# A change to a kernel

A Trainium2 kernel in raw Bass. Each change is traced through the code before it is run; then its result is given, and at the end why.

## The inputs

From the reference program:

~~~python
kernel_name = 'mk_gnn_preln_d4_gnn_r8_5c6352'
~~~

The reference program's inputs, by name, type and shape:

~~~text
x: float32 [3750, 256]
src: int32 [63750]
dst: int32 [63750]
edge_attr_64: float32 [63750, 64]
edge_type_8: int32 [63750]
L0_gnn_conv_weights: float32 [8, 4, 256, 64]
L0_gnn_attn_l: float32 [8, 4, 64]
L0_gnn_attn_r: float32 [8, 4, 64]
L0_gnn_h_bias: float32 [256]
L1_gnn_W: float32 [256, 10]
L1_gnn_bias: float32 [10]
L1_gnn_cluster_emb: float32 [10, 256]
L2_gnn_eps: float32 []
L2_gnn_ee_w1: float32 [64, 256]
L2_gnn_ee_b1: float32 [256]
L2_gnn_ee_w2: float32 [256, 256]
L2_gnn_ee_b2: float32 [256]
L2_gnn_w1: float32 [256, 1024]
L2_gnn_b1: float32 [1024]
L2_gnn_g1: float32 [1024]
L2_gnn_be1: float32 [1024]
L2_gnn_w2: float32 [1024, 1024]
L2_gnn_b2: float32 [1024]
L2_gnn_g2: float32 [1024]
L2_gnn_be2: float32 [1024]
L2_gnn_w3: float32 [1024, 256]
L2_gnn_b3: float32 [256]
L2_gnn_bn_g: float32 [256]
L2_gnn_bn_b: float32 [256]
L3_gnn_gamma: float32 [256]
L3_gnn_beta: float32 [256]
L3_gnn_W_l: float32 [256, 256]
L3_gnn_b_l: float32 [256]
L3_gnn_W_r: float32 [256, 256]
~~~

## The kernel

This version passes the check below. Parts that the changes do not touch are left out, as marked.

~~~python
from contextlib import ExitStack
import concourse.bass as bass
from concourse import mybir
P = 128
F32 = mybir.dt.float32
BF16 = mybir.dt.bfloat16
I32 = mybir.dt.int32
ALU = mybir.AluOpType
ACT = mybir.ActivationFunctionType
AX = mybir.AxisListType.X
DVE = mybir.EngineType.DVE
PE = mybir.EngineType.PE
BIG = 1e30
LN_EPS = 1e-5
class Steps:
    def __init__(self, eng, sem):
        self.eng, self.sem, self.n, self.u, self.per = eng, sem, 0, None, 0
    def __call__(self, ins):
        self.n += 1
        ins.then_inc(self.sem, 1)
        self.eng.wait_ge(self.sem, self.n if self.u is None else self.u * self.per + self.n)
# ... lines 22 to 26 left out
def gnn(nc, x, src, dst, edge_attr, edge_type, conv_w, attn_l, attn_r, h_bias, gcn_w, gcn_b, cluster,
# ... lines 28 to 31 left out
    R, H, _, DH = conv_w.shape
    RH = R * H
    K = gcn_w.shape[1]
    HID = w1.shape[1]
    ED = edge_attr.shape[1]
# ... lines 37 to 42 left out
    T = LB * LT
    IT = T // 10
    IL = IT // 2
# ... lines 46 to 49 left out
    RW = D + H
    NB = 20
    NS = T // NB
    HB_ = H * NB
# ... lines 54 to 59 left out
    NE = T // 4
# ... lines 61 to 64 left out
    key_d = nc.dram_tensor("key_d", (T * P,), F32).ap()
    xb_d = nc.dram_tensor("xb_d", (NPAD, D), F32).ap()
    with ExitStack() as ctx:
        def sb(name, shape, dt=F32):
            return ctx.enter_context(nc.sbuf_tensor(name, shape, dt))
        def sem(name):
            return ctx.enter_context(nc.semaphore(name))
        PS = ctx.enter_context(nc.psum_tensor("PS", [P, 8, 512], F32))
        X = sb("X", [P, NT, D])
        SUMS = sb("SUMS", [P, 5, AW])
        SL = sb("SL", [P, 10, D])
        OHB = sb("OHB", [P, 1280])
        AL = sb("AL", [P, 2048])
        BG = sb("BG", [P, 15872])
        DREL = sb("DREL", [P, T + 5])
        IDXST = sb("IDXST", [P, T], I32)
        IDXS = sb("IDXS", [P, T], I32)
        BASE = sb("BASE", [1, T], I32)
        VAL = sb("VAL", [P, T], BF16)
        IDENT = sb("IDENT", [P, P])
        IOTA = sb("IOTA", [P, P])
        IOTP = sb("IOTP", [P, 2])
        EPSC = sb("EPSC", [P, 1])
        W1A = sb("W1A", [ED + 1, D])
        EW2 = sb("EW2", [P, 2, D])
        GW = sb("GW", [P, 2, K])
        CE = sb("CE", [K, D])
        CW = sb("CW", [P, K])
        GB = sb("GB", [P, K])
        STAT = sb("STAT", [P, 2, 12])
        XST = sb("XST", [P, NT, 6])
        MV = sb("MV", [P, NT, 2])
        RS = sb("RS", [P, NT])
        NBI = sb("NBI", [P, NT])
        DG = sb("DG", [P, NT])
        COL = sb("COL", [P, 16])
        COL8 = sb("COL8", [P, 4, KH])
        SM = sb("SM", [P, 2, 8])
        YM = sb("YM", [P, 2, 8])
# ... lines 104 to 109 stand in the diff
        B2C, B1C, CSUM, CB2, SC2 = COL[:, 0:2], COL[:, 2:4], COL[:, 4:6], COL[:, 6:8], COL[:, 8:9]
        ACF = ACC.rearrange("p a n -> p (a n)")
        HSF = HS.rearrange("p a n -> p (a n)")
        XF = X[:, :, :].rearrange("p t n -> p (t n)")
        SLF = SL[:, :, :].rearrange("p a n -> p (a n)")
        WALL = ACF[:, 0:4096].rearrange("p (c n) -> p c n", c=2)
        ATT = ACF[:, 4096:8192].rearrange("p (i n) -> p i n", i=2)
        STAGE = ACF[:, 4096:4096 + 2 * R * RW].rearrange("p (i r n) -> p i r n", i=2, r=R)
        D80 = ACF[0:HB_, 8256:8256 + NS * P].bitcast(I32).rearrange("p (b e) -> p b e", e=P)
        TF, STF = (HSF[0:LT, 5280 + 512 * i:5792 + 512 * i] for i in range(2))
        RELQ = HSF[0:LT, 6304:6560].bitcast(BF16)
        KFR, KBR, JNR = (HSF[0:1, 5280 + 264 * i:5544 + 264 * i].bitcast(BF16)[:, 0:NS * (NB + 1)]
                         .rearrange("o (b k) -> o b k", b=NS) for i in range(3))
        DI, SI, TI = (SLF[0:LT, 512 * i:512 * i + 512].bitcast(I32) for i in range(3))
        DF, SF = (SLF[0:LT, 1536 + 512 * i:2048 + 512 * i] for i in range(2))
        RELF = SLF[0:LT, 0:512]
        TM = HSF[:, 0:T * R].rearrange("p (t r) -> p t r", r=R)
        OHT = HSF[:, 4000:5280].bitcast(BF16).rearrange("p (h q e) -> p h q e", h=2, q=2)
        ELS = HSF[:, 6560:6560 + NT * RH].rearrange("p (t r) -> p t r", r=RH)
        CONT = SLF[0:HB_, 0:1614].bitcast(BF16)[:, 0:NS * (P + 1)].rearrange("p (b e) -> p b e", b=NS)
        HB = SLF[:, 1664:1664 + D]
        EXT = SLF[:, 1920:1920 + 2 * NB * (H + 1)].rearrange("p (i k c) -> p i k c", i=2, k=NB)
        SEL = SLF[0:HB_, 2120:2504].rearrange("p (c n) -> p c n", c=3)
        ET = XF[:, 0:HB_]
        FS, MX, GX = (XF[0:HB_, 128 + P * i:256 + P * i] for i in range(3))
        ARG, EXS = XF[0:HB_, 512:513 + P], XF[0:HB_, 704:705 + P]
        SFR, SBR, KF4, KB4 = (XF[0:1, 896 + 128 * i:896 + 128 * i + H * (NB + 1)] for i in range(4))
        CFB = XF[0:1, 1408:1408 + 2 * HB_].rearrange("o (i n) -> o i n", i=2)
        FOLLOWS, FOLLOWED, JOINS = (XF[0:1, 1600 + 264 * i:1864 + 264 * i].bitcast(BF16)[:, 0:NS * (NB + 1)]
                                    .rearrange("o (b k) -> o b k", b=NS) for i in range(3))
        SOFT_TILES = 10
# ... lines 141 to 147 stand in the diff
        SOON = CT * IT
        CB = 20
        LEAD = 85
# ... lines 151 to 159 stand in the diff
        SA = BG[:, 2 * NPAD:15872]
        RB = [v.bitcast(BF16).rearrange("p (h e) -> p h e", h=2) for v in (SA[:, 6144:6784], SA[:, 7296:7936])]
        QR = SA[0:1, 6784:6784 + T].bitcast(I32)
        TMP = OHB[:, 0:10 * RH].rearrange("p (h n) -> p h n", h=2)
        ER = SA[:, 2048:2048 + NT * RH]
        ERB = SA[:, 3200:3200 + (NT + 1) * 3 * RH // 2].bitcast(BF16)
        AW_ = SA[:, 3072:3200].rearrange("p (c n) -> p c n", c=2)
        JR, WR, KR, LR = (BG[0:1, 512 * i:512 * i + T + 1] for i in range(4))
        HTR = BG[:, 15360:15872].rearrange("p (i c n) -> p i c n", i=2, c=2)
        HT1 = BG[:, 0:NT * D].rearrange("p (i c n) -> p i c n", i=NT, c=2)
# ... lines 170 to 178 stand in the diff
        OWN3 = BG[0:LT, 11344:11344 + LB * K3 // 2].bitcast(BF16).rearrange("p (b a k) -> p b a k", b=LB, a=3)
        TILE0 = BG[0:LT, 11404:11404 + NT]
        ZOWN = BG[:, 11464:11464 + NT * K].rearrange("p (t k) -> p t k", k=K)
        YS = BG[:, 12300:12300 + NT * K3 // 2].bitcast(BF16).rearrange("p (t a k) -> p t a k", a=3, k=K)
        Y = BG[:, 12800:12800 + NT * K].rearrange("p (t k) -> p t k", k=K)
        Z = BG[:, 13100:13100 + NT * K].rearrange("p (t k) -> p t k", k=K)
        ZM = BG[:, 13400:13400 + NT]
        W1S = BG[:, 0:2048].rearrange("p (c n) -> p c n", c=2)
        BR = [BG[:, 2048:3072], BG[:, 3072:4096]]
        B3R, GNR, BNR = (BG[:, 4096 + D * i:4096 + D * (i + 1)] for i in range(3))
        W2S = BG[:, 4864:13056].rearrange("p (c n) -> p c n", c=KH)
        W3S = BG[:, 13056:15104].rearrange("p (c n) -> p c n", c=KH)
        STRS = [SLF[0:K, 0:20 * P], BG[0:K, 10240:10240 + 10 * P]]
        ZR = AL[:, :].rearrange("p (i n) -> p i n", i=2)
        H1T = SLF[:, 0:2048].rearrange("p (i c n) -> p i c n", i=2, c=KH)
        HIN = OHB[:, 0:512].rearrange("p (i c n) -> p i c n", i=2, c=2)
        H2R = OHB[:, 512:1024].rearrange("p (i n) -> p i n", i=2)
        WRAW = AG[:, 1, 0:1024].rearrange("p (w o n) -> p w o n", w=2, o=2)
        WLR = AG[:, 1, 1024:2048].rearrange("p (w c n) -> p w c n", w=2, c=2)
        BLR = AG[:, 1, 2048:2304]
        GMR, BTR = BG[:, 15104:15360], OHB[:, 1024:1280]
        HR = SLF[:, 2048:2560].rearrange("p (i n) -> p i n", i=2)
        PART = [HS[:, 0, 0:NPAD].bitcast(BF16), HS[:, 1, 0:NPAD].bitcast(BF16), AG[:, 0, 0:NPAD].bitcast(BF16)]
        ZRO = SA[:, 0:AD // 4].bitcast(BF16)
        KEY0, TCOL, MULT0 = SA[:, 1088:1088 + T], SA[:, 4688:4688 + T], SA[:, 5188:5188 + T]
        KEYR = SLF[:, 0:2 * CT * P].rearrange("p (i k n) -> p i k n", i=2, k=CT)
        SAME0 = SLF[:, 2 * CT * P:5 * CT * P // 2].bitcast(BF16).rearrange("p (k n) -> p k n", k=CT)
        IDENTB = IOTA[:, 0:P // 2].bitcast(BF16)
        SG = BG[:, 0:2 * NPAD].rearrange("p (c n) -> p c n", c=2)
        VB = OHB[:, 0:1024].rearrange("p (c n) -> p c n", c=2)
        VBK = OHB[0:K3, 0:512]
        REST = OHB[:, :].rearrange("p (t n) -> p t n", t=5)
        SPLIT3 = BG[:, 2048:13568].bitcast(BF16).rearrange("p (t a n) -> p t a n", t=NT, a=3)
        def slots(*places):
            return [v[:, o:o + 512].bitcast(BF16) for v, o in places]
        AR = [slots(*((BG, 512 * k) for k in range(7))),
              slots(*((AL, 512 * k) for k in range(4)), *((BG, 13568 + 512 * k) for k in range(3))),
              slots(*((SUMS[:, 2, :], 2304 + 512 * k) for k in range(2)), *((AL, 512 * k) for k in range(4)),
                    (SUMS[:, 2, :], 3328))]
        NR = 7
        GROUPS = [(1024 * g, min(1024, 512 + N - 1024 * g)) for g in range(-(-AD // 1024))]
        S = {}
        def s(name):
            if name not in S:
                S[name] = sem(name)
# ... lines 224 to 230 stand in the diff
            "cw_ps", "base_ps", "f0_den", "n1_ps", "own_tp", "f1_tp", "w3_ps"))}
        DVE_MARKS = {n: i + 1 for i, n in enumerate((
            "relq_ready", "prep_ready", "aw_ready", "er_parts", "base_row", "er_all",
            "gat_start", "edge_start", "loop_done", "dg_in", "y_ready", "own_ready", "z_shift",
            "z_soft"))}
        PS_E = PS[0:HB_, 7, 0:P]
        PS_FIRST, PS_LAST = (PS[0:1, 7, 256 + i * H * (NB + 1):256 + (i + 1) * H * (NB + 1)] for i in range(2))
        PS_EX = PS[:, 7, 424:424 + HB_]
        PS_RESC = PS[:, 7, 504:507]
        PS_CARRY = PS[0:HB_, 7, 508:510]
        EDGE_TURN, EDGE_HIDDEN = PS[:, 6, 0:2 * P], PS[:, 6, :]
        PS_DEN = PS[:, 2, 0:NT * H3]
        PS_SUMS1 = [PS[:, i, 0:D] for i in range(2)]
        PS_ROW1 = [PS[:, 3 + i, 0:D] for i in range(2)]
        PS_LOGIT = PS[:, 5, 0:NT * K]
        PS_CB2 = PS[:, 6, 0:2]
        def adj(p, g, t):
            return (p * len(GROUPS) + g) * NT + t
        def adjacency_here(eng, p, g, t):
            n = adj(p, g, t)
            eng.wait_ge(s(f"a_in{n % NR}"), 16 * (n // NR + 1))
            return AR[p][n % NR]
        def mine(eng, ins, name, value):
            ins.then_inc(s(name), 1)
            eng.wait_ge(s(name), value)
        def pairs(eng, step=None, per=0):
            assert NJ % 3 == 0
            first = step.n if step else 0
            with eng.Fori(0, NJ // 3) as w:
                for b in range(3):
                    if step:
                        step.enter(3 * w + b, per)
                    yield 3 * w + b
                    if step:
                        assert step.n - first == per
# ... lines 266 to 268 left out
        def counted_at(n):
            b, k = n // NB, n % NB
            c = SOON + CB * b + k * CB // NB
            new = (k + 1) * CB // NB > k * CB // NB
            return c if new and c < T else None
        def ring(t):
            return SL[:, t % 10, :]
        def bc(ap, shape):
            return ap.broadcast_to(shape)
# ... lines 278 to 281 left out
        def _(sp):
            def load(dst_ap, src_ap, name):
                sp.dma_start(dst_ap, src_ap).then_inc(s(name), 16)
            def row(ap, n):
                return ap.partition_broadcast(n)
            sp.wait_ge(s("edge_pads"), 4)
# ... lines 288 to 293 left out
            for h in range(H):
# ... lines 295 to 301 left out
            sp.wait_ge(s("x_tail_zero"), 1)
            load(X[0:NTAIL, NT - 1, :], x[(NT - 1) * P:N, :], "x_in")
            for c in range(2):
                load(WALL[:, c, :].rearrange("p (r d) -> p r d", r=RH),
                     conv_w.rearrange("r h i d -> i (r h) d")[c * P:(c + 1) * P], "conv_in")
            load(ATT[:, 0, :], row(attn_l.rearrange("r h d -> (r h d)"), P), "conv_in")
            load(ATT[:, 1, :], row(attn_r.rearrange("r h d -> (r h d)"), P), "conv_in")
            with nc.allow_non_contiguous_dma(reason="small weight columns"):
                load(W1A[0:ED, :], ee_w1, "small_in")
                load(W1A[ED:ED + 1, :], ee_b1.rearrange("(o n) -> o n", o=1), "small_in")
                load(EW2[:, :, :], ee_w2.rearrange("(c p) n -> p c n", p=P), "small_in")
                load(GW[:, :, :], gcn_w.rearrange("(c p) n -> p c n", p=P), "small_in")
                load(CE[:, :], cluster, "small_in")
                load(GB[:, :], row(gcn_b, P), "small_in")
                load(B2C, ee_b2.rearrange("(c p) -> p c", p=P), "small_in")
                load(B1C, ee_b1.rearrange("(c p) -> p c", p=P), "small_in")
                load(SC2, eps.partition_broadcast(P), "small_in")
                for c in range(2):
                    load(ZR[:, 0, c * K:(c + 1) * K], cluster.rearrange("k (c p) -> c p k", p=P)[c], "small_in")
                for i, a in enumerate((g1, be1, g2, be2)):
                    load(COL8[:, i, :], a.rearrange("(c p) -> p c", p=P), "small_in")
            sp.wait_ge(s("dve_mark"), DVE_MARKS["relq_ready"])
            load(rel_d.rearrange("(b t e) -> t b e", b=LB, e=P), RELQ.rearrange("t (b e) -> t b e", b=LB), "rel_out")
            load(key_d.rearrange("(b t e) -> t b e", b=LB, e=P), KEYT.rearrange("t (b e) -> t b e", b=LB), "key_out")
            sp.wait_ge(s("n0_tp"), NT)
            load(HB, row(h_bias, P), "hb_in")
            sp.wait_ge(s("rel_out"), 16)
            sp.wait_ge(s("key_out"), 16)
            with sp.Fori(0, IT // 2) as w:
                for b in range(2):
                    u = 2 * w + b
                    for h in range(2):
                        sp.wait_ge(s("oht_ready"), 2 * u + h + 1)
                        load(RB[b][:, h, :], rel_d[bass.ds((10 * u + 5 * h) * P, 5 * P)].partition_broadcast(P),
                             f"rows{b}_in{h}")
                    sp.wait_ge(s("val_ready"), u + 1)
# ... lines 338 to 344 stand in the diff
                load(EA[v % 3][:, 0:n, :], edge_attr[4 * v * P:(4 * v + n) * P, :].rearrange("(k p) f -> p k f", p=P),
# ... lines 346 to 351 stand in the diff
            x_back(0, SOFT_TILES, "x_back0")
            sp.wait_ge(s("dve_mark"), DVE_MARKS["loop_done"])
            x_back(SOFT_TILES, NT, "x_back1")
            def adjacency(p, g, t):
                n, (c0, w) = adj(p, g, t), GROUPS[g]
                if n >= NR:
                    sp.wait_ge(s("a_used"), n - NR + 1)
                load(AR[p][n % NR][:, 0:w], a_d[t * P:(t + 1) * P, c0:c0 + w], f"a_in{n % NR}")
            def adjacency_from(p, first, last):
                for g in range(len(GROUPS)):
                    for t in range(NT):
                        if first <= g * NT + t < last:
                            adjacency(p, g, t)
            every = len(GROUPS) * NT
            for k in range(4):
                sp.wait_ge(a_set[k], 16 * len(range(k, TR, 4)))
            sp.wait_ge(s("dve_mark"), DVE_MARKS["y_ready"])
            adjacency_from(0, 0, every)
            adjacency_from(1, 0, NR)
            sp.wait_ge(s("a_used"), every)
            load(W1S, w1.rearrange("(c p) n -> p c n", p=P), "mlp_in")
            for q in range(NT // 5):
                adjacency_from(1, max(NR, 5 * q - 5), 5 * q)
                sp.wait_ge(s("n2_hr"), 5 * q + 5)
                k = 5 * q % 10
                load(h2_d[5 * q * P:5 * (q + 1) * P, :].rearrange("(t p) d -> p t d", p=P),
                     SL[:, k:k + 5, :], f"h2_out{q % 2}")
            adjacency_from(1, NT - 5, every - NT)
            def w2_rows(c):
                load(W2S[:, c, :], w2[c * P:(c + 1) * P, :], "mlp_late")
            for t in range(NT):
                adjacency(1, len(GROUPS) - 1, t)
                if t == 8 + NR - 1:
                    for v, a in ((BR[0], b1), (BR[1], b2), (B3R, b3), (GNR, bn_g), (BNR, bn_b), (GMR, gamma), (BTR, beta)):
                        load(v, row(a, P), "mlp_bias")
# ... lines 387 to 389 left out
            for c, used in ((5, 24), (6, 26), (7, 29)):
                sp.wait_ge(s("a_used"), 2 * every - NT + used)
                w2_rows(c)
            sp.wait_ge(s("a_used"), 2 * every)
            sp.wait_ge(s("mlp_in"), 16)
            load(W3S, w3.rearrange("(c p) n -> p c n", p=P), "mlp_in")
            for i in range(2):
                sp.wait_ge(s(f"h2_out{i}"), 16 * 3)
            for j in pairs(sp):
                for i in range(2):
                    sp.wait_ge(s(f"h2r_free{i}"), j + 1)
# ... lines 401 to 406 left out
            for i in range(2):
                sp.wait_ge(s(f"m_y{i}"), NJ)
            adjacency_from(2, 3, every)
            for q in range(NT // 5):
                sp.wait_ge(s("o_ready"), 5 * q + 5)
# ... lines 412 to 414 left out
            sp.wait_ge(s("out"), 16 * (NT // 5 + 1))
            for i in range(2):
                sp.wait_ge(s(f"stage_out{i}"), 16 * NJ)
        @block.gpsimd
        def _(pool):
# ... lines 420 to 431 left out
            for t in range(NT):
                pool.dma_start(rows(a_d, t).rearrange("p (a n) -> p a n", a=2),
                               bc(ZRO.unsqueeze(1), [P, 2, AD // 2])).then_inc(s("a_zero"), 16)
            pool.wait_ge(s("n0_tp"), NT)
            step(pool.memset(SEL, 0.0))
            for a in range(3):
                step(pool.affine_select(out=SEL[:, 0, :], in_=SEL[:, 0, :], compare_op=ALU.not_equal, fill=1.0,
                                        base=NB * (a * (H + 1) + 1), pattern=[[-NB, P]], channel_multiplier=1))
# ... lines 440 to 463 left out
            pool.wait_ge(s("dve_mark"), DVE_MARKS["er_all"])
# ... lines 465 to 483 left out
        def _(act):
# ... lines 485 to 516 left out
            act.activation(SUMS[:, :, :].rearrange("p a n -> p (a n)"), bc(EPSC[:, 0:1], [P, 5 * AW]), ACT.Copy,
# ... lines 518 to 521 left out
            def soft_take(b):
                act.wait_ge(s("ex_ps"), b + 1)
                act.activation(EXT[:, b % 2, :, 1:H + 1].rearrange("p k h -> p h k"),
                               PS_EX.rearrange("p (h k) -> p h k", h=H), ACT.Copy).then_inc(s("ex_sb"), 1)
            def edge_turned(v):
# ... lines 527 to 530 left out
                act.activation(EAT[v % 2][0:ED, 0::2, :], turned[0:ED, :, :], ACT.Copy).then_inc(s("ea_t"), 1)
                act.activation(EAT[v % 2][0:ED, 1::2, :], turned[ED:2 * ED, :, :], ACT.Copy).then_inc(s("ea_t"), 1)
            def edge_relu(v, q):
# ... lines 534 to 536 left out
                act.activation(HM[v % 2][:, 2 * q:2 * q + 2, :], EDGE_HIDDEN.rearrange("p (k n) -> p k n", k=2),
# ... lines 538 to 546 left out
            for b in range(NS):
                act.wait_ge(s("ex_sb"), b + 1)
                for k in range(NB):
# ... lines 550 to 552 left out
                    for q in range(H):
# ... lines 554 to 558 left out
                    if k % 4 == 2 and v + 1 < NE:
                        edge_relu(v + 1, 0)
                    if k % 4 == 3 and v + 2 < NE:
# ... lines 562 to 568 left out
            act.wait_ge(s("dve_mark"), DVE_MARKS["dg_in"])
# ... lines 570 to 588 left out
            act.wait_ge(s("dve_mark"), DVE_MARKS["z_shift"])
            act.activation(Z, Z, ACT.Exp).then_inc(s("z_exp"), 1)
            act.wait_ge(s("dve_mark"), DVE_MARKS["z_soft"])
# ... lines 592 to 695 left out
        def _(pe):
            def turn(out_ap, in_ap, k):
                return pe.transpose(out_ap, in_ap, IDENT[0:k, 0:k])
            pe.sem_inc(s("agg_ps"), 20)
            pe.wait_ge(s("const_ready"), 3)
            pe.wait_ge(s("dve_mark"), DVE_MARKS["prep_ready"])
            for bank, a in enumerate((RELF, SF, STF, TF)):
                for b in range(LB):
                    last = turn(PS[:, bank, b * LT:(b + 1) * LT], a[:, b * P:(b + 1) * P], LT)
            for bank, q in ((4, 0), (5, 2)):
                for b in range(LB):
                    last = turn(PS[0:1, bank, b * LT:(b + 1) * LT], QC[:, q, b:b + 1], LT)
            for bank, e in ((6, 0), (7, P - 1)):
                for b in range(LB):
                    last = turn(PS[0:1, bank, b * LT:(b + 1) * LT], DF[:, b * P + e:b * P + e + 1], LT)
            last.then_inc(s("prep_t"), 1)
            pe.wait_ge(s("prep_used"), 1)
            def turn_ring(l, t):
# ... lines 714 to 717 left out
                turn(PS[:, bank, 0:P], ring(t)[:, 0:P], P)
                turn(PS[:, bank, P:D], ring(t)[:, P:D], P).then_inc(s(f"n{l}_tp"), 1)
            pe.wait_ge(s("dve_mark"), DVE_MARKS["aw_ready"])
# ... lines 721 to 751 left out
            pe.wait_ge(s("dve_mark"), DVE_MARKS["base_row"])
            pe.matmul(PS[:, 3, 0:T], ONES[0:1, :], BROW, start=True, stop=True).then_inc(s("pe_mark"), 1)
            halves = 0
            for n in range(4 * NT):
                table_part(n // 4, n % 4)
                if halves * 4 * NT <= n * 2 * IT:
                    u, h = halves // 2, halves % 2
                    if h == 0:
                        _, qs = nc.values_load_multi_w_load_instructions(
                            QR[:, 10 * u:10 * u + 10], engines=[PE], min_val=0, max_val=(NT - 1) * 3 * RH,
                            skip_runtime_bounds_check_because="clamped to the last node tile when it was computed")
                    er_half(u, h, qs)
                    halves += 1
            assert halves == 2 * IT
            def soft_turn(b):
                pe.wait_ge(s("e_in"), b + 1)
                turn(PS_E, ET, P).then_inc(s("e_ps"), 1)
            def soft_ends(b):
                pe.wait_ge(s("m_local"), b + 1)
                ident = IDENT[0:HB_, 0:HB_].rearrange("p (h k) -> p h k", h=H)
                pe.matmul(PS_FIRST.rearrange("o (h k) -> o h k", h=H)[:, :, 0:NB], MX[:, 0:1], ident, is_transpose=True,
                          start=True, stop=True)
                pe.matmul(PS_LAST.rearrange("o (h k) -> o h k", h=H)[:, :, 1:NB + 1], MX[:, P - 1:P], ident,
                          is_transpose=True, start=True, stop=True).then_inc(s("ends_ps"), 1)
            def soft_carry(b):
                pe.wait_ge(s("carry"), b + 1)
                for i in range(2):
                    last = turn(PS_CARRY[:, i:i + 1], CFB[:, i, :], 1)
                last.then_inc(s("carry_ps"), 1)
            def soft_back(b):
                pe.wait_ge(s("e_exp"), b + 1)
                turn(PS_EX, EXS[:, 0:P], HB_)
                pe.matmul(PS_RESC[:, 0:1], SEL[:, 0, :], EXS[:, P:P + 1], start=True, stop=False)
                pe.matmul(PS_RESC[:, 0:1], IDENT[0:1, :], ONES[0:1, 0:1], start=False, stop=True)
                for c in range(1, 3):
                    last = pe.matmul(PS_RESC[:, c:c + 1], SEL[:, c, :], EXS[:, P:P + 1], start=True, stop=True)
                last.then_inc(s("ex_ps"), 1)
# ... lines 789 to 797 stand in the diff
                pe.matmul(at[0:EXW, 0:P], EXB[b % 2][:, k * H3:k * H3 + EXW], OHBF[:, k % 10, :, 1], start=True, stop=True)
                for c in range(2):
                    last = pe.matmul(at[:, (c + 1) * P:(c + 2) * P], RING[:, b % 3, k, c * P:(c + 1) * P],
                                     OH[:, k % 10, :], start=True, stop=True)
                last.then_inc(s("agg_ps"), 1)
            pe.wait_ge(s("sel_ready"), 1)
            def net_turn(v):
                pe.wait_ge(s(f"ea_in{v % 3}"), 16 * (v // 3 + 1) + (16 if v == NE - 1 else 0))
                if v == 1:
                    pe.wait_ge(s("ea_t"), 2)
                if v >= 2:
                    pe.wait_ge(s("hid_ready"), 2 * (v - 1) + 1)
                for k in range(2):
                    last = turn(EDGE_TURN[:, k * P:(k + 1) * P],
                                EA[v % 3][:, 2 * k:2 * k + 2, :].rearrange("p k f -> p (k f)"), P)
                last.then_inc(s("ea_used"), 1)
            def hidden(v, q):
                if v == 0 or q == 1:
                    pe.wait_ge(s("ea_t"), 2 * min(v + 2, NE))
                if v + q >= 1:
                    pe.wait_ge(s("hid_ready"), 2 * v + q)
                for k in range(2):
                    last = pe.matmul(EDGE_HIDDEN[:, k * D:(k + 1) * D], EAT[v % 2][:, 2 * q + k, :], W1A[:, :],
                                     start=True, stop=True)
                last.then_inc(s("hid_ps"), 1)
            def hidden_sum(n):
                v, k = n // 4, n % 4
                if n % 5 == 0:
                    pe.wait_ge(s("oh_ready"), n // 5 + 1)
                if k % 2 == 0:
                    pe.wait_ge(s("hid_ready"), 2 * v + k // 2 + 1)
                pe.wait_ge(s("added"), n + 8)
                for c in range(2):
                    pe.matmul(SUM_AT[n % 3][:, (3 + c) * P:(4 + c) * P], HM[v % 2][:, k, c * P:(c + 1) * P],
                              OH[:, n % 10, :], start=True, stop=True)
            pe.wait_ge(s("dve_mark"), DVE_MARKS["edge_start"])
# ... lines 834 to 853 left out
            for b in range(NS):
                for k in range(NB):
# ... lines 856 to 860 left out
                    if k % 4 == 1 and n // 4 + 2 < NE:
                        net_turn(n // 4 + 2)
                    if k % 2 == 0 and n // 4 + 1 < NE:
                        hidden(n // 4 + 1, k % 4 // 2)
            def weight_sums():
                pe.wait_ge(s("added"), T + 10)
                for t in range(NT):
                    last = turn(PS_DEN[:, H3 * t:H3 * (t + 1)], SUMS[0:H3, 0, t * P:(t + 1) * P], H3)
                last.then_inc(s("pe_mark"), 1)
            def sums_turn(t):
                if t >= 2:
                    pe.wait_ge(s("f0_done"), t - 1)
                for c in range(2):
                    last = turn(PS_SUMS1[t % 2][:, c * P:(c + 1) * P], SUMS[:, c + 1, t * P:(t + 1) * P], P)
                last.then_inc(s("f0_tp"), 1)
            def row_turn(t):
# ... lines 877 to 879 left out
                for c in range(2):
                    last = turn(PS_ROW1[t % 2][:, c * P:(c + 1) * P], ring(t)[:, c * P:(c + 1) * P], P)
# ... lines 882 to 908 left out
            def cluster_turn(t):
                return turn(PS[:, 4 + t // 15, t % 15 * K3:(t % 15 + 1) * K3], ACC[0:K3, 1, t * P:(t + 1) * P], K3)
            pe.wait_ge(s("ys_ready"), 1)
            turned = 0
            for g, (c0, w) in enumerate(GROUPS):
                if g >= 2:
                    pe.wait_ge(s("d_free"), g - 1)
                if g == 2:
                    pe.wait_ge(s("deg_sb"), 8)
                    for b in range(LB):
                        last = turn(PS[0:LT, 7, b * K3:(b + 1) * K3], VBK[:, b * LT:(b + 1) * LT], K3)
# ... lines 920 to 929 left out
                if g == 2:
                    pe.wait_ge(s("dve_mark"), DVE_MARKS["own_ready"])
# ... lines 932 to 943 left out
            pe.wait_ge(s("dve_mark"), DVE_MARKS["z_soft"])
            for q in range(NQ + 1):
                if q < NQ:
                    if q >= 4:
                        pe.wait_ge(s("g1_st"), q - 3)
                    for t in range(4 * q, min(4 * q + 4, NT)):
                        last = turn(PS[0:K, q % 4, (t % 4) * P:(t % 4 + 1) * P], Z[:, t, :], P)
# ... lines 951 to 998 left out
            def turn_hidden(i, j, l):
# ... lines 1000 to 1002 left out
                for c in range(KH):
                    last = turn(PS[:, 4 + 2 * i + c // 4, (c % 4) * P:(c % 4 + 1) * P], ZR[:, i, c * P:(c + 1) * P], P)
# ... lines 1005 to 1033 left out
            for w in range(2):
                pe.wait_ge(s("m_out1"), NJ + 1)
                for c in range(2):
                    for o in range(2):
                        last = turn(PS[:, 6 + w, (2 * c + o) * P:(2 * c + o + 1) * P], WRAW[:, w, o, c * P:(c + 1) * P], P)
# ... lines 1039 to 1087 left out
        def _(dve):
            step = Steps(dve, s("dve_steps"))
            tt, ts, stt, cp = dve.tensor_tensor, dve.tensor_scalar, dve.scalar_tensor_tensor, dve.tensor_copy
# ... lines 1091 to 1102 left out
            step(ts(QC[:, 0, :], v3(DF)[:, :, 0], float(N), None, ALU.min))
            step(cp(QI[:, 0, :], QC[:, 0, :]))
            step(ts(QI[:, 1, :], QI[:, 0, :], 7, 7, ALU.logical_shift_right, ALU.logical_shift_left))
            step(cp(QC[:, 1, :], QI[:, 1, :]))
            step(ts(QC[:, 2, :], QC[:, 1, :], 3.0 * RH / P, None, ALU.mult))
            step(tt(v3(RELF), v3(DF), bc(QC[:, 0, :].unsqueeze(2), [LT, LB, P]), ALU.subtract))
            step(stt(out=KEYT, in0=SF, scalar=4096.0, in1=RELF, op0=ALU.mult, op1=ALU.add))
            tt(v3(RELQ), v3(DF), bc(QC[:, 1, :].unsqueeze(2), [LT, LB, P]), ALU.subtract).then_inc(s("dve_mark"), 1)
            dve.engine_nop().then_inc(s("dve_mark"), 1)
# ... lines 1112 to 1119 left out
            mine(dve, tt(TM, bc(PS[:, 3, 0:T].unsqueeze(2), [P, T, R]), bc(IOTA[:, 0:R].unsqueeze(1), [P, T, R]),
                         ALU.is_equal), "prep_used", 1)
# ... lines 1122 to 1124 left out
            step(tt(JR[:, 1:T], PS[0:1, 6, 1:T], LR[:, 0:T - 1], ALU.is_equal))
            step(tt(WR[:, 0:T], PS[0:1, 6, 0:T], LR[:, 0:T], ALU.is_equal))
            for row, first, to in ((KFR, 0, 1), (KBR, 1, 0)):
                step(tt(KR[:, 0:T], WR[:, 0:T], JR[:, first:first + T], ALU.mult))
                step(dve.memset(row, -BIG))
                step(ts(row[:, :, to:to + NB], b20(KR[:, 0:T]), BIG, -BIG, ALU.mult, ALU.add))
            step(ts(JNR[:, :, 0:NB], b20(JR[:, 0:T]), BIG, -BIG, ALU.mult, ALU.add))
            step(ts(JNR[:, :, NB], b20(JR[:, 1:T + 1])[:, :, NB - 1], BIG, -BIG, ALU.mult, ALU.add))
# ... lines 1133 to 1163 left out
            cp(CSR, bc(CSUM.unsqueeze(2), [P, 2, P])).then_inc(s("dve_mark"), 1)
# ... lines 1165 to 1189 left out
            dve.engine_nop().then_inc(s("dve_mark"), 1)
            cp(BROW, BASE[:, :]).then_inc(s("dve_mark"), 1)
# ... lines 1192 to 1195 left out
            step(ts(MULT0, MULT0, float(N), 512.0, ALU.min, ALU.add))
            step(tt(TCOL, TCOL, MULT0, ALU.subtract))
            step(stt(out=TCOL, in0=DREL[:, 0:T], scalar=0.0, in1=TCOL, op0=ALU.is_equal, op1=ALU.mult))
# ... lines 1199 to 1203 left out
            def dst_one_hot(u, h, b, v):
                dve.wait_ge(s(f"rows{b}_in{h}"), 16 * (1 + h) * (v + 1))
                ts(OHT[:, h, 0, :], RB[b][:, h, :], IOTP[:, 0:1], None, ALU.is_equal)
                mine(dve, ts(OHT[:, h, 1, :], RB[b][:, h, :], IOTP[:, 1:2], None, ALU.is_equal), "oht_ready", 2 * u + h + 5)
            def counts(u, b):
                for k in range(CT):
                    n = bass.ds(CT * u + k, 1)
                    last = ts(SAME0[:, k, :], KEYR[:, b, k, :], KEY0[:, n], 0.0, ALU.is_equal, ALU.add,
# ... lines 1212 to 1216 left out
            def er_step(u, following=None):
# ... lines 1218 to 1226 left out
                step(tt(tm.rearrange("p (k h) -> p k h", h=H), tm.rearrange("p (k h) -> p k h", h=H),
                        bc(TM[:, bass.ds(10 * u, 10), :].rearrange("p k r -> p (k r)").unsqueeze(2), [P, 10 * R, H]),
                        ALU.mult))
                step(dve.tensor_reduce(AL[:, bass.ds(10 * u * H, 10 * H)].rearrange("p (k h) -> p k h", h=H),
                                       tm.rearrange("p (k r h) -> p k h r", k=10, h=H), AX, ALU.add))
# ... lines 1232 to 1236 left out
            tt(X[:, :, :], X[:, :, :], bc(HB.unsqueeze(1), [P, NT, D]), ALU.add).then_inc(s("x_biased"), 1)
# ... lines 1238 to 1241 left out
            with dve.Fori(0, IT // 2 - 1) as w:
# ... lines 1243 to 1245 left out
                step.leave(IT // 2 - 1)
            er_step(IT - 2, (1, IT // 2 - 1))
            er_step(IT - 1)
            dve.wait_ge(s("x_out"), 16)
            cp(KEY, KEY0).then_inc(s("dve_mark"), 1)
            for to, row in ((FOLLOWS, KFR), (FOLLOWED, KBR), (JOINS, JNR)):
                step(cp(to, row))
            for i in range(2):
                step(dve.memset(EAT[i][ED:ED + 1, :, :], 1.0))
            dve.wait_ge(s("dst_in"), 16 * 3 * H)
            step(dve.memset(CONT, 0.0))
            step(tt(CONT[:, :, 1:P], D80[:, :, 1:P], D80[:, :, 0:P - 1], ALU.is_equal))
            ts(CONT, CONT, BIG, -BIG, ALU.mult, ALU.add).then_inc(s("cont_ready"), 1)
# ... lines 1259 to 1262 left out
            step(dve.memset(PS[0:1, 7, 256:256 + 2 * H * (NB + 1)], -BIG))
            dve.sem_inc(s("dve_mark"), 2)
            h3 = lambda a: a.rearrange("o (h k) -> o h k", h=H)
            def soft_in(b):
                dve.wait_ge(rows_in[b % 3], 16 * NB * (b // 3 + 1))
                step(tt(ET.rearrange("p (h k) -> p k h", h=H), RING[:, b % 3, :, D:RW],
                        AL[:, H * NB * b:H * NB * (b + 1)].rearrange("p (k h) -> p k h", h=H), ALU.add))
                stt(out=ET, in0=ET, scalar=0.2, in1=ET, op0=ALU.mult, op1=ALU.max).then_inc(s("e_in"), 1)
                step(cp(h3(KF4), bc(FOLLOWS[:, b:b + 1, :], [1, H, NB + 1])))
                step(cp(h3(KB4), bc(FOLLOWED[:, b:b + 1, :], [1, H, NB + 1])))
# ... lines 1273 to 1280 left out
            def soft_rows(b):
# ... lines 1282 to 1286 left out
                step(tt(h3(CFB[:, 0, :]), h3(SFR)[:, :, 0:NB], bc(JOINS[:, b:b + 1, 0:NB], [1, H, NB]), ALU.add))
                tt(h3(CFB[:, 1, :]), h3(SBR)[:, :, 1:NB + 1], bc(JOINS[:, b:b + 1, 1:NB + 1], [1, H, NB]),
# ... lines 1289 to 1297 left out
            def gat_one_hot(n):
                k = slice(5 * (n % 2), 5 * (n % 2) + 5)
                mine(dve, tt(OH[:, k, :], bc(IOTA[:, :].unsqueeze(1), [P, 5, P]),
                             bc(DREL[:, 5 * n:5 * n + 5].unsqueeze(2), [P, 5, P]), ALU.is_equal), "oh_ready", n + 1)
            def soft_split(b):
                dve.wait_ge(s("ex_sb"), b + 1)
                parts = EXB[b % 2][:, 0:NB * H3].rearrange("p (k a c) -> p k a c", k=NB, a=3)
                step(cp(parts[:, :, 0, :], EXT[:, b % 2, :, :]))
                step(tt(EXR, EXT[:, b % 2, :, :], parts[:, :, 0, :], ALU.subtract))
                step(cp(parts[:, :, 1, :], EXR))
                step(tt(EXR, EXR, parts[:, :, 1, :], ALU.subtract))
                cp(parts[:, :, 2, :], EXR).then_inc(s("ex_split"), 1)
            for v in EXB:
                step(dve.memset(v, 0.0))
            gat_one_hot(0)
            for part in (soft_in, soft_local, soft_rows, soft_shift, soft_split):
                part(0)
            dve.wait_ge(s("acc_zero"), 1)
            dve.sem_inc(s("added"), 10)
            SOFT_DVE = {2: soft_in, 4: soft_local, 7: soft_rows, 10: soft_shift, 18: soft_split}
            for b in range(NS):
                _, base = nc.values_load_multi_w_load_instructions(
                    BASE[:, NB * b:NB * (b + 1)], engines=[DVE], min_val=0, max_val=N,
                    skip_runtime_bounds_check_because="clamped to N when it was computed")
                for k in range(NB):
                    n = NB * b + k
                    if k % 10 == 0:
                        gat_one_hot(n // 5 + 1)
                    if b > 0 and k == 0:
                        dve.wait_ge(s("ex_ps"), b + 1)
                        dve.wait_ge(s("added"), n + 10)
                        c = SUMS[:, 0:3, bass.ds(base[0], 1)]
                        step(tt(c, c, PS_RESC.unsqueeze(2), ALU.mult))
                        if SOON + CB * (b - 1) < TR:
                            v = slice(SOON + CB * (b - 1), min(SOON + CB * b, T))
                            cp(VAL[:, v], MULT[:, v]).then_inc(s("val_batch"), 1)
                    if b + 1 < NS and k in SOFT_DVE:
                        SOFT_DVE[k](b + 1)
                    dve.wait_ge(s("agg_ps"), n + 21)
                    a = SUMS[:, :, bass.ds(base[k], P)]
                    add = tt(a, a, SUM_AT[n % 3].rearrange("p (a n) -> p a n", a=5), ALU.add)
                    add._wait_ge(s("added"), n + 10)
                    c = counted_at(n)
# ... lines 1341 to 1347 stand in the diff
            dve.wait_ge(s("added"), T + 10)
            dve.wait_ge(s("val_batch"), -(-(TR - SOON) // CB))
            dve.sem_inc(s("dve_mark"), 1)
            def bases(first, n):
                _, base = nc.values_load_multi_w_load_instructions(
                    BASE[:, first:first + n], engines=[DVE], min_val=0, max_val=N,
                    skip_runtime_bounds_check_because="clamped to N when it was computed")
                return base
            def first_one_hot(b, q):
                return stt(out=FIRST[:, b, 5 * q * P:5 * (q + 1) * P].rearrange("p (t n) -> p t n", t=5),
                    in0=bc(IOTA[0:LT, :].unsqueeze(1), [LT, 5, P]), scalar=QC[:, 0, b:b + 1],
                    in1=bc(TILE0[:, 5 * q:5 * q + 5].unsqueeze(2), [LT, 5, P]), op0=ALU.subtract, op1=ALU.is_equal)
            def attention_weights():
                dve.wait_ge(s("pe_mark"), PE_MARKS["f0_den"])
                step(dve.tensor_reduce(DEN, PS_DEN.rearrange("p (t a c) -> p t c a", t=NT, a=3), AX, ALU.add))
                step(ts(RDN, DEN[:, :, 1:H + 1], 1e-30, None, ALU.max))
                cp(DG[:, :], DEN[:, :, 0]).then_inc(s("dve_mark"), 1)
                step(dve.reciprocal(RDN, RDN))
            def attention_out(t):
                dve.wait_ge(s("f0_tp"), t + 1)
                for h in range(H):
                    o = slice(h * DH, (h + 1) * DH)
                    last = stt(out=X[:, t, o], in0=PS_SUMS1[t % 2][:, o], scalar=RDN[:, t, h:h + 1], in1=X[:, t, o],
                               op0=ALU.mult, op1=ALU.add)
                last.then_inc(s("f0_done"), 1)
                dve.wait_ge(s("f0_done"), t + 1)
                return dve.bn_stats(XST[:, t, :], X[:, t, :])
            def group_means(g):
                for t in range(GT * g, GT * (g + 1)):
                    last = dve.bn_aggr(MV[:, t, :], XST[:, t, :])
                last.then_inc(s("norm_stats"), 1)
            def group_scale(g):
                v = slice(GT * g, GT * (g + 1))
                dve.wait_ge(s("norm_sqrt"), g + 2)
                step(dve.reciprocal(RS[:, v], RS[:, v]))
                stt(out=NBI[:, v], in0=MV[:, v, 0], scalar=-1.0, in1=RS[:, v], op0=ALU.mult, op1=ALU.mult)\
# ... lines 1384 to 1387 left out
            def home():
                step(ts(TILE0, IOTA[0:LT, 0:NT], -float(P), None, ALU.mult))
# ... lines 1390 to 1410 left out
            def logits_out():
                dve.wait_ge(s("pe_mark"), PE_MARKS["n1_ps"])
                step(tt(Y, PS_LOGIT.rearrange("p (t k) -> p t k", k=K), bc(CW[:, :].unsqueeze(1), [P, NT, K]), ALU.add))
                tt(Y, Y, bc(DG[:, :].unsqueeze(2), [P, NT, K]), ALU.mult).then_inc(s("dve_mark"), 1)
                dve.wait_ge(s("dve_mark"), DVE_MARKS["y_ready"])
                step(tt(CB2, PS_CB2, B2C, ALU.add))
                step(ts(SC2, SC2, 2.0, None, ALU.add))
            def cluster_sums():
                for g, (c0, w) in enumerate(GROUPS):
# ... lines 1420 to 1425 left out
                    if g == 1:
# ... lines 1427 to 1433 left out
                        dve.engine_nop().then_inc(s("dve_mark"), 1)
# ... lines 1435 to 1473 left out
            step(tt(Z, Z, bc(DG[:, :].unsqueeze(2), [P, NT, K]), ALU.mult))
            step(tt(Z, Z, bc(GB[:, :].unsqueeze(1), [P, NT, K]), ALU.add))
            step(dve.tensor_reduce(ZM, Z, AX, ALU.max))
            tt(Z, Z, bc(ZM.unsqueeze(2), [P, NT, K]), ALU.subtract).then_inc(s("dve_mark"), 1)
# ... lines 1478 to 1480 left out
            tt(Z, Z, bc(ZM.unsqueeze(2), [P, NT, K]), ALU.mult).then_inc(s("dve_mark"), 1)
# ... lines 1482 to 1494 left out
            for q in range(NT // 5):
                k = 5 * q % 10
                split_rest(q, 1, SL[:, k:k + 5, :], SPLIT3[:, 5 * q:5 * q + 5, 0, :])
                for t in range(5 * q, 5 * q + 5):
# ... lines 1499 to 1501 left out
                    for c in range(2):
                        last = ts(AG[:, c, t * P:(t + 1) * P], PS[:, 4 + t % 4, c * P:(c + 1) * P], SC2, CB2[:, c:c + 1],
# ... lines 1504 to 1536 left out
            def dense_out(i, j):
# ... lines 1538 to 1547 left out
                step(ts(yr, yr, YM[:, i, 3:4], YM[:, i, 4:5], ALU.mult, ALU.add))
# ... lines 1549 to 1552 left out
            def mean_factor(j):
                a = SUMS[:, 0:1, bass.ds(2 * j * P, 2 * P)]
                step(ts(a, a, 1.0, None, ALU.max))
# ... lines 1556 to 1576 left out
            def rows_affine(p):
                dve.wait_ge(s("l3_a"), 7 * p + 4)
                step(tt(HR, HR, bc(GMR.unsqueeze(1), [P, 2, D]), ALU.mult))
                step(tt(HR, HR, bc(BTR.unsqueeze(1), [P, 2, D]), ALU.add))
                ts(HR, HR, 0.0, None, ALU.max).then_inc(s("l3_d"), 1)
# ... lines 1582 to 1623 left out
            step(tt(X[:, :, :], X[:, :, :], bc(BLR.unsqueeze(1), [P, NT, D]), ALU.add))
# ... lines 1625 to 1628 left out
            def mean_of(q):
                v = slice(5 * q * P, 5 * (q + 1) * P)
                tt(SG[:, :, v], SG[:, :, v], bc(SUMS[:, 0:1, v], [P, 2, 5 * P]), ALU.mult).then_inc(s("o_mean"), 1)
# ... lines 1632 to 1664 left out
~~~

## The check

Each version is built for the chip and then run in the instruction-level simulator with its race detector on. The run must end, and the outputs must be finite and agree with the reference within bounds. A version can fail by a data race, a semaphore race, a deadlock, NaN or inf, wrong values, a read of memory that it has not written, or a refusal by the build. The simulator fills memory that was never written with NaN and refuses most reads of bytes that still belong to an earlier tile.

## Change 1, to the kernel above

~~~diff
--- before.py
+++ after.py
@@ -104,6 +104,7 @@
         QC = sb("QC", [LT, 4, LB])
         QI = sb("QI", [LT, 2, LB], I32)
         ONES = sb("ONES", [P, P])
+        KROWS = sb("KROWS", [P, P])
         ACC, HS = SUMS[:, 0:3, :], SUMS[:, 3:5, :]
         AG = SUMS[:, 1:3, :]
         DEG = SUMS[:, 0, :]
@@ -141,7 +142,7 @@
         H3 = 3 * (H + 1)
         EXW = 65
         EXB = [v.bitcast(BF16) for v in (SLF[:, 1664:1839], BG[:, 15600:15775])]
-        EXR = XF[:, 7528:7528 + NB * (H + 1)].rearrange("p (k c) -> p k c", k=NB)
+        EXR = XF[:, 7296:7296 + NB * (H + 1)].rearrange("p (k c) -> p k c", k=NB)
         DEN = OHB[:, 0:NT * (H + 1)].rearrange("p (t c) -> p t c", t=NT)
         RDN = OHB[:, 1024:1024 + NT * H].rearrange("p (t h) -> p t h", h=H)
         CT = 3
@@ -151,9 +152,11 @@
         NG = 3
         GT = NT // NG
         HOME_LAG = GT + 3
-        KEY, MULT = XF[:, 2560:2560 + T], XF[:, 3060:3060 + T]
+        KEY, MULT = XF[:, 2392:2392 + T], XF[:, 2892:2892 + T]
         KEYT = HSF[0:LT, 6816:7328]
-        SAME = XF[:, 3560:3688].bitcast(BF16).rearrange("p (i n) -> p i n", i=2)
+        SAME = XF[:, 3392:3456].bitcast(BF16)
+        KROW = [XF[:, 7396 + P * i:7396 + P * (i + 1)] for i in range(2)] + [KROWS[:, :]]
+        KROW_IN = [("rows0_in0", IT // 2), ("rows1_in0", IT // 2), ("rows0_in1", IT)]
         BROW = OHB[0:1, 320:320 + T]
         RING = BG[:, 0:3 * NB * RW].rearrange("p (i k n) -> p i k n", i=3, k=NB)
         HT = BG[:, 0:2 * NPAD].rearrange("p (c n) -> p c n", c=2)
@@ -170,9 +173,9 @@
         CSR = AL[:, D:2 * D].rearrange("p (c n) -> p c n", c=2)
         OH = OHB[:, :].rearrange("p (k n) -> p k n", k=10)
         OHBF = OHB[:, :].bitcast(BF16).rearrange("p (k n two) -> p k n two", k=10, two=2)
-        EA = [XF[:, 3688 + 256 * i:3944 + 256 * i].rearrange("p (k n) -> p k n", k=4) for i in range(3)]
-        EAT = [XF[0:ED + 1, 4456 + 512 * i:4968 + 512 * i].rearrange("p (k n) -> p k n", k=4) for i in range(2)]
-        HM = [XF[:, 5480 + 1024 * i:6504 + 1024 * i].rearrange("p (k n) -> p k n", k=4) for i in range(2)]
+        EA = [XF[:, 3456 + 256 * i:3712 + 256 * i].rearrange("p (k n) -> p k n", k=4) for i in range(3)]
+        EAT = [XF[0:ED + 1, 4224 + 512 * i:4736 + 512 * i].rearrange("p (k n) -> p k n", k=4) for i in range(2)]
+        HM = [XF[:, 5248 + 1024 * i:6272 + 1024 * i].rearrange("p (k n) -> p k n", k=4) for i in range(2)]
         FIRST = BG[0:LT, 3584:3584 + LB * NPAD // 2].bitcast(BF16).rearrange("p (b n) -> p b n", b=LB)
         OWN, OWNR = (BG[0:LT, 11264 + LB * K * i:11264 + LB * K * (i + 1)].rearrange("p (b k) -> p b k", b=LB)
                      for i in range(2))
@@ -224,7 +227,6 @@
             return S[name]
         PSF = PS[:, :, :].rearrange("p a n -> p (a n)")
         SUM_AT = [PSF[:, 1024 * i + P:1024 * i + 6 * P] for i in range(3)]
-        KEY_AT = [PSF[:, 1024 * i:1024 * i + P] for i in range(3)]
         a_set = [sem(f"a_set{k}") for k in range(4)]
         rows_in = [sem(f"rows_in{k}") for k in range(3)]
         PE_MARKS = {n: i + 1 for i, n in enumerate((
@@ -338,7 +340,7 @@
                     load(KEYR[:, b, :, :].rearrange("p k n -> p (k n)"),
                          key_d[bass.ds(CT * u * P, CT * P)].partition_broadcast(P), f"rows{b}_in1")
             sp.wait_ge(s("x_out"), 16)
-            for v in range(NE):
+            def edge_rows(v):
                 if v >= 3:
                     sp.wait_ge(s("ea_used"), v - 2)
                 n = min(4, EFULL - 4 * v)
@@ -346,6 +348,18 @@
                      f"ea_in{v % 3}")
                 if n < 4:
                     load(EA[v % 3][0:ETAIL, n, :], edge_attr[EFULL * P:E, :], f"ea_in{v % 3}")
+            def key_row(n):
+                c = counted_at(n)
+                if c is not None:
+                    if n >= 3:
+                        sp.wait_ge(s("added"), 10 + n - 2)
+                    load(KROW[n % 3], key_d[c * P:(c + 1) * P].partition_broadcast(P), KROW_IN[n % 3][0])
+            for v in range(3):
+                edge_rows(v)
+            for n in range(T):
+                key_row(n)
+                if n % 4 == 0 and n // 4 + 3 < NE:
+                    edge_rows(n // 4 + 3)
             def x_back(t0, t1, name):
                 load(X[:, t0:t1, :], xb_d[t0 * P:t1 * P, :].rearrange("(t p) d -> p t d", p=P), name)
             sp.wait_ge(s("ex_ps"), NS)
@@ -789,9 +803,6 @@
             def gat_sum(b, k):
                 n = NB * b + k
                 at = SUM_AT[n % 3]
-                c = counted_at(n)
-                if c is not None:
-                    turn(KEY_AT[n % 3], bc(KEY[:, c:c + 1], [P, P]), P)
                 if k == 0:
                     pe.wait_ge(s("ex_split"), b + 1)
                 pe.wait_ge(s("msg_ready"), n + 1)
@@ -1341,7 +1352,9 @@
                     if c is None:
                         add.then_inc(s("added"), 1)
                     else:
-                        ts(SAME[:, n % 2, :], KEY_AT[n % 3], KEY[:, c:c + 1], 0.0, ALU.is_equal, ALU.add,
+                        rows_sem, before = KROW_IN[n % 3]
+                        dve.wait_ge(s(rows_sem), 16 * (before + n // 3 + 1))
+                        ts(SAME, KROW[n % 3], KEY[:, c:c + 1], 0.0, ALU.is_equal, ALU.add,
                            accum_out=MULT[:, c:c + 1]).then_inc(s("added"), 1)
                     if k % 10 == 6 and n // 5 + 1 < T // 5:
                         gat_one_hot(n // 5 + 1)
~~~

### Trace

1. The hunks, in order.
- New SBUF tensor `KROWS` [P, P] fp32.
- `EXR` moves to `XF` 7296.
- `KEY`, `MULT` move to 2392, 2892; `SAME` shrinks to one slot at 3392:3456; `KROW` gets two slots in `XF` at 7396 and 7524, plus `KROWS`; `KROW_IN` names three existing semaphores with base counts.
- `EA`, `EAT`, `HM` move down by 232 columns.
- `KEY_AT` (PSUM) is removed.
- SP: the edge loop becomes `edge_rows`; `key_row` loads `key_d` rows into `KROW`; the two are interleaved.
- PE: the transpose into `KEY_AT` is removed.
- DVE: waits on the `KROW_IN` semaphore, then compares `KROW[n % 3]` with `KEY` into `SAME`.

2. Sizes. `NT` is 30 by the `used` values up to 29 and `5 * q` with three stores per `h2_out`. The old gap 2560 to 3060 gives `T` at most 500; take 500, so `IT` = 50, `NS` = 25, `NE` = 125, `SOON` = 150. `XF` has 30 × 256 = 7680 columns.

3. Do the moved views overlap? `JOINS` ends at 1864 + 528 = 2392. `KEY` 2392:2892, `MULT` 2892:3392, `SAME` 3392:3456 (128 bf16, matching a `KROW` row), `EA` to 4224, `EAT` to 5248, `HM` to 7296, `EXR` 100 columns to 7396, `KROW` to 7652, below 7680. All are disjoint. `SOFT_TILES` = 10 covers columns 0:2560, and `x_back(0, SOFT_TILES, "x_back0")` writes them after `sp.wait_ge(s("ex_ps"), NS)`. `KEY` formerly began exactly at 2560; now `KEY` columns 0 to 167 lie in that range. Step 9 takes this up.

4. `KROWS` adds 512 bytes per partition. Large tensors in fp32 columns: `X` 7680, `SL` 2560, `OHB` 1280, `AL` 2048, `BG` 15872, and `SUMS` 5 × `AW`, with `AW` defined in omitted lines. The total cannot be formed exactly. Placing the third slot outside `XF` suggests a tight budget, so a refusal stays possible but is not shown.

5. Which n are counted? With `CB` = `NB` = 20, `new` is always true and c = 150 + n, so n = 0 to 349 are counted, contiguously. Slot n % 3 therefore has received n // 3 + 1 loads at step n, which matches `16 * (before + n // 3 + 1)`.

6. Base counts. In the `Fori(0, IT // 2)` loop `rows0_in0` and `rows1_in0` get one load per trip, 25 each, equal to `IT // 2`. `rows0_in1` gets the `RB` load and the `KEYR` load per trip, 50, equal to `IT`, and consistent with `16 * (1 + h) * (v + 1)` in `dst_one_hot`. For n = 0 the wait is 16 × 26 = 416, for n = 2 it is 16 × 51 = 816, for n = 349 (slot 1) 16 × (25 + 117) = 2272. Can an early load blur an earlier wait? `key_row(0..2)` has no wait of its own, so `rows0_in0` can move past 400 while DVE's last wait for 400 is pending. The Trainium skill, page "DMA: Bandwidth & Descriptors", warns that two DMAs in flight on one semaphore can fill each other's count. In the last trip SP passes `oht_ready` >= 2u + h + 1 = 99 or 100 for u = 49, while DVE's count for (u, h) is 2u + h + 5; so count 99 is the one-hot of u = 47. That does not show that DVE has passed its waits for u = 48 and 49. After the loop SP waits on `x_out`, whose producer is in omitted lines and follows `x_biased`, incremented before DVE's `Fori`. The printed lines do not order the loads of u = 48 (`rows0_in0`, `rows0_in1`) before `key_row(0)` and `key_row(2)`.

7. Step 6 checked further. After the u = 48 loads SP runs `val_ready` >= 49, the `KEYR` load, then u = 49 with `val_ready` >= 50. If `val_ready` counts `counts(u)` with a lead of two, 50 means `counts(47)` is done, not 48. The increment and any lead are in omitted lines. Then three `edge_rows` with no waits (v < 3), then `key_row(0)` increments `rows0_in0`. DVE's wait `rows0_in0` >= 400 for u = 48 can be met with parts of load 26 standing in for load 25. For u = 49, `rows1_in0` load 25 is issued and `key_row(1)` follows with only `val_ready` >= 50 between them. SP cannot be waiting for something that follows its own `KEYR` load of u = 48 in every reading: with two buffers b, the wait before refilling `KEYR[:, b]` for u needs only `counts(u - 2)`. For `rows0_in1`, the `KEYR` load of u = 48 (count 800) is followed by `val_ready` >= 50, meaning `counts(47)`, and then `key_row(2)`, issued after `edge_rows(3)`, which waits on `ea_used` >= 1. That follows `edge_start`, which DVE marks after all its `er_step` work, so n = 1 and n = 2 are ordered: `edge_rows(3)` comes right after `key_row(0)`. Only `key_row(0)` precedes it.

8. `key_row(0)` alone. Its semaphore is `rows0_in0`, last waited at 400 for u = 48, h = 0, which gives `oht_ready` 101. SP's highest printed wait is 100. That leaves DVE's wait for 400 unordered with the new increments, unless `val_ready` >= 50 lies later in DVE's program. DVE's one-hots run ahead through `following`: `er_step(IT - 2, (1, IT // 2 - 1))` does the one-hot of u = 49, so that of u = 48 runs inside `er_step(47)`. Whether `counts(47)` comes after it is in omitted lines. Its destination, `XF` 7396:7524, is ordered after `x_out`, and no other view covers it. Open, not shown to fail.

9. `KEY` against `x_back0`. `KEY` is read at c = 150 + n, so columns 150 to 167 lie below 2560, read at n = 0 to 17. SP's last `key_row(349)` waits for `added` >= 357, after those reads completed, and `x_back0` follows in SP's program. `cp(KEY, KEY0)` is earlier still. Closed by that wait.

10. Slot reuse. `key_row(n)` waits for `added` >= n + 8, the increment of step n − 3 (step m gives m + 11), carried by the `ts` that read the slot. `KROWS` is loaded at n = 2 before its read.

11. Single `SAME`. Steps n and n + 1 both write it on DVE. Between them the add of n + 1 carries `_wait_ge(s("added"), n + 11)`, met by the completion of step n's `ts`, and the next `ts` follows that add in the in-order queue. The write pair is ordered. The `ts` has one SBUF tensor and a pointer scalar, all from partition 0, which is legal.

12. Deadlock? `edge_rows(n // 4 + 3)` at n = 4j waits for `ea_used` >= j + 1, that is `net_turn(j)`, issued at PE step 4(j − 2) + 1. It needs `ea_in` of j, loaded at SP step 4(j − 3). `net_turn(j + 3)` runs at PE step 4j + 5, and SP reaches step 4j once DVE finishes 4j − 3. For j = 0, `net_turn(0)` waits on `edge_start`, which does not depend on `key_row`. No cycle. The removed PE transpose carried no wait.

13. Weighing. Layout, counts, reuse and progress close on printed lines. The riskiest access is `key_row(0)` incrementing `rows0_in0` while DVE's wait for 400 may be pending; its order rests on `val_ready` >= 50, whose increment is left out. No failure follows from the printed lines, so the forecast is a pass, with a semaphore race as the main alternative.

Verdict before the run: it passes the check (chance of passing: 57 in 100).

### Result

The version failed with a semaphore race.

~~~text
SemaphoreRace: SP (I-180) increments semaphore 120:rows0_in0 from 400 to 416 and is not ordered after DVE (I-30554)'s wait for it >= 400, which can be met by SP (I-121) (incremented it to 400) and also by this update: on hardware the wait may pass after either.
~~~

## Trying a fix

Steps 6 to 8 found it: SP's I-180 is `key_row(0)`, raising `rows0_in0` from 400 to 416, unordered with DVE I-30554's wait for 400. SP must first wait for a mark after every `er_step`; `er_all`, on `cp(KEY, KEY0)`, is the earliest printed and covers all three semaphores.

~~~diff
--- before.py
+++ after.py
@@ -357,4 +357,5 @@
             for v in range(3):
                 edge_rows(v)
+            sp.wait_ge(s("dve_mark"), DVE_MARKS["er_all"])
             for n in range(T):
                 key_row(n)
~~~

The mark's increment follows all of DVE's row waits in `er_step`, so the first key loads can no longer meet them. It needs `x_out` and, of SP's loads, only those issued before the new wait, and Pool already waits for the same value, so no cycle shows. Later loads on each semaphore follow `added`, after the preceding read. What remains is a second fault hidden so far in the moved `XF` views or in left-out lines. Chance of passing: 84 in 100.

The patched version passed the check.

The run confirms that DVE's wait for 400 now comes before the first key load; the patched version was not run on a chip. The patch cures the fault. That `er_all` follows all of DVE's row waits rests on `er_step`, partly left out. It gives up overlap of `key_row(0)` with the end of DVE's `er_step` work, while `edge_rows(0)` to `edge_rows(2)` still go first. A wait inside `key_row` at n = 0 would also serve.

## Why change 1 failed

An increment is safe when it is ordered after the wait, or after the increments that the wait counted; `key_row(0)` had neither order, as the run showed. Before the change no printed line raised `rows0_in0` past its last loop count, so nothing later could meet DVE's last wait.

The Trainium skill, page "DMA: Bandwidth & Descriptors", states that a later DMA's early engine completions can fill an earlier DMA's count on a shared semaphore. A chip could therefore read stale `RB` rows (not run).

The trace in hindsight. Steps 6 to 8 found the exact pair. Step 8 then ended "Open, not shown to fail", and step 13 turned that into "No failure follows from the printed lines".

That assumed, unchecked, that `val_ready` >= 50 closed the gap. Step 7 itself had read `val_ready` as a release of `KEYR` reaching only `counts(47)`, and no printed wait reaches u = 48. An unordered increment with no printed closing line pointed to a semaphore race.

Step 8's "no other view covers it" is loose: `X` covers those bytes, and the `x_out` wait protects them. Two statements were false, and the end of step 7 overturned both: step 6's claim that the printed lines leave `key_row(2)` unordered, and step 7's claim that only `val_ready` >= 50 stands before `key_row(1)`. Both loads follow `edge_rows(3)` and its wait for `ea_used` >= 1. The only printed increment of `ea_used` is in `net_turn`, and no call of it can come before PE's wait for `edge_start`: the printed lines from its definition to that wait hold none. The counts 416, 816 and 2272 recount correctly, and the passing run of the patched version agrees with the base counts.

To carry over. When new DMA loads reuse a semaphore from an earlier phase with a base count, find what orders the first new load after the consumer's last wait on the old count, or after the increments which that wait counted; a guard such as `n >= 3` leaves the first trips without one. If no printed line gives either order, a semaphore race is the likelier outcome, though a left-out line may still close it.
